# A change to a kernel

A Trainium2 kernel in raw Bass. Each change is traced through the code before it is run; then its result is given, and at the end why.

## The inputs

From the reference program:

~~~python
kernel_name = 'mk_dlrm_tower_d1_rec_r8_a25f33'
~~~

The reference program's inputs, by name, type and shape:

~~~text
dense_ctx: float32 [512, 16]
ids: int32 [512, 32]
tbl_0: float32 [125000, 64]
tbl_1: float32 [125000, 64]
tbl_2: float32 [125000, 64]
tbl_3: float32 [1250, 64]
tbl_4: float32 [1000, 64]
tbl_5: float32 [12500, 64]
tbl_6: float32 [12500, 64]
tbl_7: float32 [12500, 64]
tbl_8: float32 [1250, 64]
tbl_9: float32 [1250, 64]
tbl_10: float32 [1000, 64]
tbl_11: float32 [1250, 64]
tbl_12: float32 [1250, 64]
tbl_13: float32 [1000, 64]
tbl_14: float32 [1250, 64]
tbl_15: float32 [1250, 64]
tbl_16: float32 [1000, 64]
tbl_17: float32 [1250, 64]
tbl_18: float32 [1250, 64]
tbl_19: float32 [1000, 64]
tbl_20: float32 [1250, 64]
tbl_21: float32 [1250, 64]
tbl_22: float32 [1250, 64]
tbl_23: float32 [1250, 64]
tbl_24: float32 [1250, 64]
tbl_25: float32 [12500, 64]
tbl_26: float32 [1250, 64]
tbl_27: float32 [12500, 64]
tbl_28: float32 [12500, 64]
tbl_29: float32 [1250, 64]
tbl_30: float32 [12500, 64]
tbl_31: float32 [1250, 64]
W_top1: float32 [272, 512]
b_top1: float32 [512]
W_top2: float32 [512, 256]
b_top2: float32 [256]
W_top3: float32 [256, 1]
L0_rec_W0: float32 [128, 1024]
L0_rec_b0: float32 [128]
L0_rec_W1: float32 [128, 4096]
L0_rec_b1: float32 [128]
~~~

## The kernel

This version passes the check below.

~~~python
import concourse.bass as bass
from concourse import mybir
from contextlib import ExitStack
import numpy as np
B = 512
M = 32
D = 64
O = 128
HALF = M // 2
SHIFTS = 4
LAST = 4
QUART = HALF // 2
GRAM = QUART
OUTER, INNER, SQUARE, NEXT = 0, 16, 24, 32
NEAR = QUART * (QUART + 1) // 2
FAR = HALF
PAIRS = NEAR + 2 * FAR
COLS = PAIRS + GRAM + 1
VCOLS = NEAR + 1 + FAR
WIDE_Z = HALF + QUART
NEAR_X, FAR_X = QUART * WIDE_Z, QUART * HALF
UNIT = 32
SUB = UNIT // 2
GROUP = 8
UNITS = 4
CHUNK = UNIT * UNITS
CHUNKS = B // CHUNK
ALL = CHUNKS * UNITS
PER_GATHER = 128 // M
TILES = UNIT // PER_GATHER
NARROW = 2
BLOCKS = [(u, 2) for u in range(0, ALL - 2, 2)] + [(ALL - 2, 1), (ALL - 1, 1)]
TOP1, TOP2 = 512, 256
DENSE = 16
BANK = 512
W1_PARTS = (0, 2, 8, 16, 24, 32)
def build(nc, table, ids, base, w1t, w0p, w0x, w0g, cin_b, top1, top1d, top2, top3, b_top, dense, out):
    F32, I32 = mybir.dt.float32, mybir.dt.int32
    ALU, ACT = mybir.AluOpType, mybir.ActivationFunctionType
    with ExitStack() as ctx:
        def sb(name, cols, dt=F32):
            return ctx.enter_context(nc.sbuf_tensor(name, [128, cols], dt))
        def sem(name):
            return ctx.enter_context(nc.semaphore(name))
        def at(t, col, dims, part=0, parts=128):
            row = t[:, :].ap[0][0]
            return bass.AP(t[:, :].tensor, part * row + col, [[row, parts]] + dims)
        t_sb = sb("t_sb", 2 * COLS * CHUNK)
        coef = sb("coef", M * (NEAR_X + FAR_X))
        coef_t_at = COLS * CHUNK
        rows = sb("rows", UNITS * TILES * D)
        prod = [sb(f"prod{n}", SUB // 2 * 4 * COLS) for n in range(4)]
        xx = [sb(f"xx{n}", SUB * M) for n in range(2)]
        w1_sb = sb("w1_sb", M * O)
        w0g_sb = sb("w0g_sb", GRAM * O)
        ident = sb("ident", 128)
        stack = [sb(f"stack{n}", UNIT * n) for n in (1, 2)]
        acc_sb = [sb(f"acc_sb{n}", 2 * O) for n in range(2)]
        hid1 = [sb(f"hid1_{n}", TOP1) for n in range(2)]
        hid2 = [sb(f"hid2_{n}", TOP2) for n in range(2)]
        y_sb = sb("y_sb", B)
        cin_bias = sb("cin_bias", 4)
        top_bias = sb("top_bias", 6)
        top3_sb = sb("top3_sb", 2)
        idx = sb("idx", ALL * TILES, I32)
        cross = coef
        far_at = M * NEAR_X
        near_in, far_in = 0, 2 * 4 * (NEAR + 1)
        cross_in = far_in + 2 * 2 * 4 * FAR
        base_in = cross_in + 2 * 4 * QUART * WIDE_Z
        ids_in = base_in + idx.shape[1]
        w0p_at = coef_t_at + 128 * VCOLS
        w0x_at = w0p_at + 2 * 4 * VCOLS
        top1_at, top1d_at = 0, 2 * TOP1
        top2_at = top1d_at + TOP1
        dense_at = top2_at + 4 * TOP2
        z_at = dense_at + B
        psum = ctx.enter_context(nc.psum_tensor("psum", [128, 8 * BANK], F32))
        def bank(n, col=0, cols=BANK, part=0, parts=128):
            return psum[part:part + parts, n * BANK + col:n * BANK + col + cols]
        XT = (0, 6)
        ACC = 1
        TG = 2
        TOP = 7
        Z_BANK = [TOP] * 6 + [XT[0]] * 3
        C_BANKS = (TOP, ACC, TG, TG + 1)
        W_BANKS = (TG, TG + 1, TG + 2, TG + 3, ACC, TOP)
        ids_in_sb = sem("ids_in_sb")
        w0p_in_sb, w0x_in_sb = sem("w0p_in_sb"), sem("w0x_in_sb")
        w1_in_sb = [sem(f"w1_in_sb{n}") for n in range(len(W1_PARTS) - 1)]
        small_in_sb = sem("small_in_sb")
        top_in_sb = sem("top_in_sb")
        w0g_in_sb = sem("w0g_in_sb")
        idx_ready = sem("idx_ready")
        ident_zero, ident_ready = sem("ident_zero"), sem("ident_ready")
        gathered = [[sem(f"gathered{s}_{g}") for g in range(2)] for s in range(UNITS)]
        xt_done = sem("xt_done")
        xx_ready = sem("xx_ready")
        gram_ready = sem("gram_ready")
        prod_ready = sem("prod_ready")
        fills_ready = sem("fills_ready")
        w0_ready = sem("w0_ready")
        bias_ready = sem("bias_ready")
        t_done = sem("t_done")
        t_copied = [sem(f"t_copied{p}") for p in range(2)]
        packed = [sem(f"packed{b}") for b in range(len(BLOCKS))]
        block_done = sem("block_done")
        acc_copied = sem("acc_copied")
        z_done, z_copied = sem("z_done"), sem("z_copied")
        stack_ready = sem("stack_ready")
        u_done = sem("u_done")
        u_copied = sem("u_copied")
        fold_step = sem("fold_step")
        coef_tr = sem("coef_tr")
        coef_ready = [sem(f"coef_ready{n}") for n in range(2)]
        l1_done, l1_ready = sem("l1_done"), sem("l1_ready")
        l2_done, l2_ready = sem("l2_done"), sem("l2_ready")
        l3_done, l3_ready = sem("l3_done"), sem("l3_ready")
        stored = sem("stored")
        SLOTS = [(n, 2) for n in range(0, M, 2)]
        STEPS_W = (("near", 0), ("near", 1), ("far", 0), ("far", 1), ("near", 2), ("near", 3))
        for kind, n in STEPS_W:
            SLOTS += [(QUART * n + x, 2) for x in range(0, QUART, 2)] if kind == "near" else [(HALF * n + x, 4) for x in range(0, HALF, 4)]
        FIRST = M // 2
        V_GROUPS = -(-VCOLS // 4)
        COPIER = [n % 2 for n in range(V_GROUPS)]
        FOLD_ALL = 12
        TOP_DMAS = 6
        def wait(eng, s, n):
            if n > 0:
                eng.wait_ge(s, n)
        block = ctx.enter_context(nc.Block())
        def t_at(u):
            return u // UNITS % 2 * COLS * CHUNK + u % UNITS * UNIT
        def copier(group, p):
            return int(p == 1 and (group % 2 == 1 if 8 <= group < 4 * (ALL - 1) else group < 8 or group % 4 > 1))
        def copied(n, groups):
            return sum(copier(i, p) == n if i // 4 >= NARROW else p == n == 0 for i in range(groups) for p in range(2))
        def transpose_rows(pe, u, g):
            pe.wait_ge(gathered[u % UNITS][g], 16 * TILES // 2 * (u // UNITS + 1))
            for ready in (xx_ready, prod_ready):
                wait(pe, ready, 2 * (u - 1) + g + 1)
            for t in range(TILES // 4):
                c = (u % UNITS * TILES + TILES // 2 * g + 2 * t) * D
                last = pe.matmul(bank(XT[g], 128 * t, 128), rows[:, c:c + 2 * D], ident[:, :],
                                 is_transpose=True, start=True, stop=True)
            last.then_inc(xt_done, 1)
        def narrow_group(pe, u, v):
            g = v // 2
            p, x0 = prod[2 * (u % 2) + g], g * SUB // 2 * M
            for n in range(GROUP // 2):
                j = GROUP // 2 * (v % 2) + n
                x = x0 + j * M
                for k in range(2):
                    for e in range(2):
                        y = (4 * j + 2 * k + e) * COLS
                        for r in range(2):
                            last = pe.matmul(bank(TG + 2 * (v % 2) + r, n * COLS, COLS, 32 * (2 * e + k), M),
                                             xx[u % 2][D * r:D * (r + 1), x:x + M],
                                             p[D * r:D * (r + 1), y:y + COLS], start=True, stop=True)
            return last
        def wide_group(pe, u, v):
            g = v // 2
            p, x0 = prod[2 * (u % 2) + g], g * SUB // 2 * M
            for n in range(2):
                for i in range(2):
                    j = 4 * (v % 2) + 2 * i + n
                    x, y = x0 + j * M, 4 * j * COLS
                    for k in range(2):
                        for r in range(2):
                            last = pe.matmul(bank(TG + 2 * (v % 2) + r, 2 * n * COLS, 2 * COLS, 32 * (2 * i + k), M),
                                             xx[u % 2][D * r:D * (r + 1), x:x + M],
                                             p[D * r:D * (r + 1), y + 2 * k * COLS:y + 2 * (k + 1) * COLS],
                                             start=True, stop=True)
            return last
        def t_group(pe, u, v):
            if v % 2 == 0:
                pe.wait_ge(gram_ready, 2 * u + v // 2 + 1)
                pe.wait_ge(prod_ready, 2 * u + v // 2 + 1)
            for n in range(2):
                wait(pe, t_copied[n], copied(n, 4 * u + v - 1))
            last = (narrow_group if u < NARROW else wide_group)(pe, u, v)
            last.then_inc(t_done, 1)
        def t_half(pe, u, g):
            t_group(pe, u, 2 * g)
            t_group(pe, u, 2 * g + 1)
        def copy_t(eng, copy, n, u, v):
            if u == UNITS and v < 2:
                eng.wait_ge(coef_tr, V_GROUPS)
            if u >= 2 * UNITS:
                eng.wait_ge(block_done, (u - 2 * UNITS) // 2 + 1)
            eng.wait_ge(t_done, 4 * u + v + 1)
            if u < NARROW:
                src = at(psum, (TG + 2 * (v % 2)) * BANK, [[1, COLS], [BANK, 2], [COLS, GROUP // 2]])
                dst = at(t_sb, t_at(u) + v * GROUP // 2, [[CHUNK, COLS], [SUB, 2], [1, GROUP // 2]])
                copy(dst, src).then_inc(t_copied[n], 1)
            for p in range(2 if u >= NARROW else 0):
                if copier(4 * u + v, p) != n:
                    continue
                for e in range(2):
                    src = at(psum, (TG + 2 * (v % 2)) * BANK + e * COLS, [[1, COLS], [BANK, 2], [2 * COLS, 2]], D * p, D)
                    dst = at(t_sb, t_at(u) + v * GROUP + 4 * p, [[CHUNK, COLS], [2, 2], [1, 2]], D * e, D)
                    last = copy(dst, src)
                last.then_inc(t_copied[n], 1)
        def act_copy_t(act, u, v):
            copy_t(act, lambda o, i: act.activation(o, i, ACT.Copy), 0, u, v)
        def dve_copy_t(dve, u, v):
            copy_t(dve, dve.tensor_copy, 1, u, v)
        def act_xx(act, u, g):
            act.wait_ge(xt_done, 2 * u + g + 1)
            wait(act, t_done, 4 * (u - 2) + 2 * (g + 1))
            x0 = g * SUB // 2 * M
            act.activation(xx[u % 2][:, x0:x0 + SUB // 2 * M], bank(XT[g], 0, SUB // 2 * M), ACT.Copy).then_inc(xx_ready, 1)
        def act_gram(act, u, g):
            act.wait_ge(xx_ready, 2 * u + g + 1)
            wait(act, t_done, 4 * (u - 2) + 2 * (g + 1))
            src = at(xx[u % 2], g * SUB // 2 * M, [[GRAM, 2 * SUB], [1, GRAM]])
            dst = at(prod[2 * (u % 2) + g], PAIRS, [[COLS, 2 * SUB], [1, GRAM]])
            act.activation(dst, src, ACT.Copy).then_inc(gram_ready, 1)
        def products(dve, u, g):
            p, x, x0 = prod[2 * (u % 2) + g], xx[u % 2], g * SUB // 2 * M
            dve.wait_ge(xt_done, 2 * u + g + 1)
            dve.wait_ge(xx_ready, 2 * u + g + 1)
            wait(dve, t_done, 4 * (u - 2) + 2 * (g + 1))
            def pairs(col, out, first, a, second, b):
                return dve.tensor_tensor(at(p, col, out), at(psum, XT[g] * BANK + a, first), at(x, x0 + b, second), ALU.mult)
            pairs(OUTER, [[COLS, 2 * SUB], [4, 4], [1, 4]], [[QUART, 2 * SUB], [1, 4], [0, 4]], 0,
                  [[QUART, 2 * SUB], [0, 4], [1, 4]], 4)
            pairs(INNER, [[COLS, 2 * SUB], [4, 2], [2, 2], [1, 2]], [[QUART, 2 * SUB], [4, 2], [1, 2], [0, 2]], 0,
                  [[QUART, 2 * SUB], [4, 2], [0, 2], [1, 2]], 2)
            pairs(SQUARE, [[COLS, 2 * SUB], [1, QUART]], [[QUART, 2 * SUB], [1, QUART]], 0,
                  [[QUART, 2 * SUB], [1, QUART]], 0)
            pairs(NEXT, [[COLS, 2 * SUB], [1, 4]], [[QUART, 2 * SUB], [2, 4]], 0, [[QUART, 2 * SUB], [2, 4]], 1)
            pairs(NEAR, [[COLS, 2 * SUB], [1, 2 * FAR]], [[HALF, SUB], [1, QUART], [0, QUART]], 0,
                  [[HALF, SUB], [0, QUART], [1, QUART]], QUART).then_inc(prod_ready, 1)
        Z_HALF, Z_QUART = (QUART, 0, 0, 0), (0, HALF, HALF, HALF)
        def w_bank(n):
            return W_BANKS[n % len(W_BANKS)]
        def w_bank_free(pe, n):
            wait(pe, u_copied, n - len(W_BANKS) + 1)
        def pair_products(pe, n):
            x0, count = SLOTS[n]
            w_bank_free(pe, n)
            if n == 0:
                pe.wait_ge(w0_ready, 1)
            for x in range(x0, x0 + count):
                if x in W1_PARTS:
                    pe.wait_ge(w1_in_sb[W1_PARTS.index(x)], 16)
                last = pe.matmul(bank(w_bank(n), (x - x0) * 4 * VCOLS, 4 * VCOLS), w1_sb[:, x * O:(x + 1) * O],
                                 at(t_sb, w0p_at + x // HALF * 4 * VCOLS, [[1, 4 * VCOLS]]), start=True, stop=True)
            last.then_inc(u_done, 1)
        def near_products(pe, n):
            x0, count = SLOTS[n]
            w_bank_free(pe, n)
            if n == FIRST:
                pe.wait_ge(w0_ready, 2)
            for x in range(x0, x0 + count):
                last = pe.matmul(bank(w_bank(n), (x - x0) * NEAR_X, NEAR_X), w1_sb[:, x * O:(x + 1) * O],
                                 at(t_sb, w0x_at + x // QUART * NEAR_X, [[1, NEAR_X]]), start=True, stop=True)
            last.then_inc(u_done, 1)
        def far_products(pe, n):
            x0, count = SLOTS[n]
            w_bank_free(pe, n)
            q = x0 // QUART ^ 1
            for x in range(x0, x0 + count):
                last = pe.matmul(bank(w_bank(n), (x - x0) * FAR_X, FAR_X), w1_sb[:, x * O:(x + 1) * O],
                                 at(t_sb, w0x_at + q * NEAR_X + Z_HALF[q], [[WIDE_Z, QUART], [1, HALF]]), start=True, stop=True)
            last.then_inc(u_done, 1)
        def copy_pairs(act, n):
            act.wait_ge(u_done, n + 1)
            src = at(psum, w_bank(n) * BANK, [[4 * VCOLS, 2], [VCOLS, 4], [1, VCOLS]])
            dst = at(t_sb, coef_t_at + SLOTS[n][0], [[1, 2], [M, 4], [128, VCOLS]])
            act.activation(dst, src, ACT.Copy).then_inc(u_copied, 1)
        def copy_cross(act, n):
            x0, count = SLOTS[n]
            c, size = (x0 * NEAR_X, 2 * NEAR_X) if count == 2 else (far_at + x0 * FAR_X, 4 * FAR_X)
            act.wait_ge(u_done, n + 1)
            act.activation(cross[:, c:c + size], bank(w_bank(n), 0, size), ACT.Copy).then_inc(u_copied, 1)
        def add_cross(dve, col, block, field, dims, src, src_dims):
            dst = coef_t_at + col * 128 + M * block + field
            return dve.tensor_tensor(at(t_sb, dst, dims), at(t_sb, dst, dims), at(cross, src, src_dims), ALU.add)
        def near_parts(q):
            k, e = divmod(q, 2)
            if q in (0, 3):
                return [(0, QUART if q == 0 else 0, WIDE_Z)]
            return [(Z_HALF[q], HALF * (1 - k), HALF), (Z_QUART[q], HALF * k + QUART * (1 - e), QUART)]
        def fold_near(dve, q, second):
            YS, XS, block, x = WIDE_Z, NEAR_X, 2 * (q % 2) + q // 2, q * QUART
            for z, f, n in near_parts(q):
                def add(col, dims, x_n, y_n, strides):
                    return add_cross(dve, col, block, f, [[128 * d, c] for d, c in dims] + [[1, n]],
                                     (x + x_n) * XS + y_n * YS + z, [[d, c] for d, (_, c) in zip(strides, dims)] + [[1, n]])
                add(OUTER, [(4, 4), (1, 4)], *((4, 0, (YS, XS)) if second else (0, 4, (XS, YS))))
                for m in (0, 4):
                    add(INNER + m, [(2, 2), (1, 2)], *((m + 2, m, (YS, XS)) if second else (m, m + 2, (XS, YS))))
                last = add(NEXT, [(1, 4)], *((1, 0) if second else (0, 1)), (2 * XS + 2 * YS,))
                if not second:
                    last = add(SQUARE, [(1, QUART)], 0, 0, (XS + YS,))
            last.then_inc(fold_step, 1)
        def fold_far(dve, k, second):
            def add(col, blocks, dims, x, a, src_dims):
                block = [[M * (blocks[1] - blocks[0]), len(blocks)]]
                return add_cross(dve, NEAR + 1 + col, blocks[0], HALF * (1 - k), block + dims + [[1, HALF]],
                                 far_at + (HALF * k + x) * FAR_X + a * HALF, src_dims + [[1, HALF]])
            for half in range(1 if k == 0 else 2):
                blocks, step = ((0, 1, 2, 3), 2) if k == 0 else ((1 - half, 3 - half), 4)
                if second:
                    for n in range(2):
                        last = add(n * QUART, blocks, [[128, QUART]], QUART, 2 * half + n, [[step * HALF, len(blocks)], [FAR_X, QUART]])
                else:
                    last = add(0, blocks, [[128, FAR]], 2 * half, 0, [[step * FAR_X, len(blocks)], [HALF, FAR]])
            last.then_inc(fold_step, 1)
        def copied_w(dve, step):
            dve.wait_ge(u_copied, FIRST + 4 * (step + 1))
        def transpose_coef(pe, n):
            if n == 0:
                pe.wait_ge(fold_step, FOLD_ALL)
            if n >= 4:
                pe.wait_ge(coef_ready[COPIER[n - 4]], COPIER[:n - 3].count(COPIER[n - 4]))
            for i in range(4 * n, min(4 * n + 4, VCOLS)):
                c = coef_t_at + i * 128
                last = pe.matmul(bank(C_BANKS[n % 4], (i - 4 * n) * 128, 128), t_sb[:, c:c + 128],
                                 ident[:, :], is_transpose=True, start=True, stop=True)
            last.then_inc(coef_tr, 1)
        def copy_coef(eng, copy, n):
            c = min(4, VCOLS - 4 * n) * O
            eng.wait_ge(coef_tr, n + 1)
            copy(coef[:, 4 * n * O:4 * n * O + c], bank(C_BANKS[n % 4], 0, c)).then_inc(coef_ready[COPIER[n]], 1)
        PARTS = (0, 13, 25, NEAR + 1, VCOLS)
        T_COL = [*range(NEAR), COLS - 1, *range(NEAR, NEAR + FAR)]
        def pack(sp, b):
            u, units = BLOCKS[b]
            for n in range(2):
                wait(sp, t_copied[n], copied(n, 4 * (u + units)))
            for e in range(2):
                for k in range(2):
                    dims = [[CHUNK, FAR], [1, units * UNIT]]
                    c, p = t_at(u) + NEAR * CHUNK, 2 * M * e + HALF * (1 - k)
                    sp.dma_start(at(t_sb, c, dims, p + M * (1 - k), HALF),
                                 at(t_sb, c + FAR * CHUNK, dims, p + M * k, HALF)).then_inc(packed[b], 16)
        def contract(pe, b, part):
            u, units = BLOCKS[b]
            if part == 0:
                for n in range(2):
                    wait(pe, t_copied[n], copied(n, 4 * (u + units)))
                wait(pe, acc_copied, b)
                for i in range(GRAM):
                    contract_tile(pe, b, i, GRAM, 0, PAIRS + i, w0g_sb[:, i * O:(i + 1) * O])
            if part == 3:
                pe.wait_ge(packed[b], 4 * 16)
            for i in range(PARTS[part], PARTS[part + 1]):
                last = contract_tile(pe, b, i, VCOLS, 1, T_COL[i], coef[:, i * O:(i + 1) * O])
            if part == 3:
                last.then_inc(block_done, 1)
        def contract_tile(pe, b, i, n, half, col, w):
            u, units = BLOCKS[b]
            width = units * UNIT
            places = 128 // width
            c, j = t_at(u) + col * CHUNK, i % places * width
            return pe.matmul(bank(ACC, half * O, O, j, width), t_sb[:, c:c + width], w,
                             start=i < places, stop=i >= n - places, tile_position=(0, j))
        def copy_acc(eng, copy, b):
            eng.wait_ge(block_done, b + 1)
            wait(eng, z_done, b - 1)
            copy(acc_sb[b % 2][:, :], bank(ACC, 0, 2 * O)).then_inc(acc_copied, 1)
        def z_out(b, n):
            width = BLOCKS[b][1] * UNIT
            return bank(Z_BANK[b], 2 * O + n * width, width)
        def sum_z(pe, b):
            if b == 0:
                pe.wait_ge(stack_ready, 2)
            pe.wait_ge(acc_copied, b + 1)
            if Z_BANK[b] == TOP:
                wait(pe, l3_ready, b // 2)
            wait(pe, z_copied, b)
            for n in range(2):
                last = pe.matmul(z_out(b, n), acc_sb[b % 2][:, n * O:(n + 1) * O], stack[BLOCKS[b][1] - 1][:, :],
                                 start=True, stop=True)
            last.then_inc(z_done, 1)
        def copy_z(act, b):
            act.wait_ge(z_done, b + 1)
            u, units = BLOCKS[b]
            for n in range(2):
                last = act.activation(at(w1_sb, z_at + n * B + u * UNIT, [[1, units * UNIT]]), z_out(b, n),
                                      ACT.Identity, bias=cin_bias[:, 2 + n:3 + n])
            last.then_inc(z_copied, 1)
        END = CHUNKS - 1
        L1_LAST = [bank(TG + j, 0, CHUNK) for j in range(TOP1 // 128)]
        L2_LAST = [bank(XT[0], 0, CHUNK), bank(ACC, 0, CHUNK)]
        L3_LAST = bank(TG, 0, CHUNK, 0, 1)
        Z_BLOCKS = [sum(u < UNITS * (c + 1) for u, units in BLOCKS) for c in range(CHUNKS)]
        def l1_out(c, j):
            return L1_LAST[j] if c == END else bank(TOP, j * CHUNK, CHUNK)
        def l2_out(c, j):
            return L2_LAST[j] if c == END else bank(TOP, j * CHUNK, CHUNK)
        def l3_out(c):
            return L3_LAST if c == END else bank(TOP, 2 * CHUNK, CHUNK, 0, 1)
        def l1(pe, c):
            if c == 0:
                pe.wait_ge(top_in_sb, TOP_DMAS * 16)
            def dense_part(j):
                pe.matmul(l1_out(c, j), w1_sb[:, top1d_at + 128 * j:top1d_at + 128 * (j + 1)],
                          w1_sb[:, dense_at + c * CHUNK:dense_at + (c + 1) * CHUNK], start=True, stop=False)
            for j in range(TOP1 // 128 if c == END else 0):
                dense_part(j)
            pe.wait_ge(z_copied, Z_BLOCKS[c])
            for j in range(TOP1 // 128):
                if c < END:
                    dense_part(j)
                for n in range(2):
                    w, z = top1_at + n * TOP1 + 128 * j, z_at + n * B + c * CHUNK
                    last = pe.matmul(l1_out(c, j), w1_sb[:, w:w + 128], w1_sb[:, z:z + CHUNK], start=False, stop=(n == 1))
                if c == END or j == TOP1 // 128 - 1:
                    last.then_inc(l1_done, 1)
        def l1_relu(act, c):
            for j in range(TOP1 // 128):
                act.wait_ge(l1_done, c + 1 + (j if c == END else 0))
                act.activation(hid1[c % 2][:, j * CHUNK:(j + 1) * CHUNK], l1_out(c, j), ACT.Relu,
                               bias=top_bias[:, j:j + 1]).then_inc(l1_ready, 1)
        def l2(pe, c):
            for j in range(TOP2 // 128):
                for n in range(TOP1 // 128):
                    if j == 0 and (c == END or n == 0):
                        pe.wait_ge(l1_ready, TOP1 // 128 * c + (n + 1 if c == END else TOP1 // 128))
                    w = top2_at + n * TOP2 + 128 * j
                    last = pe.matmul(l2_out(c, j), w1_sb[:, w:w + 128], hid1[c % 2][:, n * CHUNK:(n + 1) * CHUNK],
                                     start=(n == 0), stop=(n == 3))
                if c == END or j == TOP2 // 128 - 1:
                    last.then_inc(l2_done, 1)
        def l2_relu(act, c):
            for j in range(TOP2 // 128):
                act.wait_ge(l2_done, c + 1 + (j if c == END else 0))
                act.activation(hid2[c % 2][:, j * CHUNK:(j + 1) * CHUNK], l2_out(c, j), ACT.Relu,
                               bias=top_bias[:, 4 + j:5 + j]).then_inc(l2_ready, 1)
        def l3(pe, c):
            for n in range(TOP2 // 128):
                if c == END or n == 0:
                    pe.wait_ge(l2_ready, TOP2 // 128 * c + (n + 1 if c == END else TOP2 // 128))
                last = pe.matmul(l3_out(c), top3_sb[:, n:n + 1], hid2[c % 2][:, n * CHUNK:(n + 1) * CHUNK],
                                 start=(n == 0), stop=(n == 1))
            last.then_inc(l3_done, 1)
        def copy_y(act, c):
            act.wait_ge(l3_done, c + 1)
            act.activation(y_sb[0:1, c * CHUNK:(c + 1) * CHUNK], l3_out(c), ACT.Copy).then_inc(l3_ready, 1)
        EVEN = 12
        def top_step(u, n):
            c = (u - n) // UNITS
            return c if 0 <= c < END - 1 and u == UNITS * c + n else None
        @block.sync
        def _(sp):
            sp.dma_start(at(t_sb, ids_in, [[1, idx.shape[1]]]).bitcast(I32), ids).then_inc(ids_in_sb, 16)
            sp.dma_start(at(t_sb, near_in, [[1, cross_in - near_in]]), w0p).then_inc(w0p_in_sb, 16)
            for n, (x0, x1) in enumerate(zip(W1_PARTS, W1_PARTS[1:])):
                sp.dma_start(w1_sb[:, x0 * O:x1 * O], w1t[:, x0 * O:x1 * O]).then_inc(w1_in_sb[n], 16)
            sp.dma_start(at(t_sb, cross_in, [[1, base_in - cross_in]]), w0x).then_inc(w0x_in_sb, 16)
            sp.dma_start(cin_bias[:, 0:2], cin_b).then_inc(small_in_sb, 16)
            sp.dma_start(top_bias[:, :], b_top).then_inc(small_in_sb, 16)
            sp.dma_start(w0g_sb[:, :], w0g).then_inc(w0g_in_sb, 16)
            sp.wait_ge(u_done, len(SLOTS))
            sp.dma_start(top3_sb[:, :], top3).then_inc(top_in_sb, 16)
            pack(sp, 0)
            sp.wait_ge(t_done, 4 * 3)
            sp.dma_start(w1_sb[:, top1_at:top1_at + TOP1], top1[:, 0:TOP1]).then_inc(top_in_sb, 16)
            sp.wait_ge(t_done, 4 * 4)
            sp.dma_start(w1_sb[:, top1_at + TOP1:top1_at + 2 * TOP1], top1[:, TOP1:2 * TOP1]).then_inc(top_in_sb, 16)
            pack(sp, 1)
            sp.wait_ge(t_done, 4 * 5)
            sp.dma_start(w1_sb[:, top2_at:top2_at + 4 * TOP2], top2).then_inc(top_in_sb, 16)
            sp.wait_ge(t_done, 4 * 6)
            sp.dma_start(w1_sb[:, top1d_at:top1d_at + TOP1], top1d).then_inc(top_in_sb, 16)
            sp.dma_start(w1_sb[:, dense_at:dense_at + B], dense).then_inc(top_in_sb, 16)
            for b in range(2, len(BLOCKS)):
                pack(sp, b)
            sp.wait_ge(l3_ready, CHUNKS)
            sp.dma_start(out, y_sb[0:1, :]).then_inc(stored, 16)
            sp.wait_ge(stored, 16)
        @block.gpsimd
        def _(pool):
            pool.memset(ident[:, :], 0.0).then_inc(ident_zero, 1)
            pool.wait_ge(ident_zero, 1)
            pool.affine_select(out=ident[:, :], in_=ident[:, :], compare_op=ALU.not_equal, fill=1.0, base=0,
                               pattern=[[-1, 128]], channel_multiplier=1).then_inc(ident_ready, 1)
            pool.wait_ge(idx_ready, 1)
            for u in range(ALL):
                s = u % UNITS
                for n in range(TILES):
                    if u >= UNITS and n % (TILES // 2) == 0:
                        pool.wait_ge(xt_done, 2 * (u - UNITS) + n // (TILES // 2) + 1)
                    c = (s * TILES + n) * D
                    g = u * TILES + n
                    pool.indirect_dma_start(rows[:, c:c + D], None, table[:, :],
                                            bass.IndirectOffsetOnAxis(ap=idx[:, g:g + 1], axis=0))\
                        .then_inc(gathered[s][n // (TILES // 2)], 16)
        @block.tensor
        def _(pe):
            pe.wait_ge(ident_ready, 1)
            for n in range(10):
                pe.matmul(bank(TG, 0, 128), ident[:, :], ident[:, :], start=True, stop=True)
            for n in range(FIRST):
                if n == 9:
                    transpose_rows(pe, 0, 0)
                pair_products(pe, n)
            transpose_rows(pe, 0, 1)
            for step, (kind, _) in enumerate(STEPS_W):
                for n in range(FIRST + 4 * step, FIRST + 4 * (step + 1)):
                    (near_products if kind == "near" else far_products)(pe, n)
                    if n in (FIRST + 6, FIRST + 10):
                        transpose_rows(pe, 1, (FIRST + 6, FIRST + 10).index(n))
                    if n == FIRST + 21:
                        transpose_rows(pe, 2, 0)
            pe.wait_ge(u_copied, len(SLOTS))
            pe.wait_ge(fills_ready, 1)
            for u in range(NARROW):
                t_half(pe, u, 0)
                t_half(pe, u, 1)
            transpose_rows(pe, 2, 1)
            for n in range(V_GROUPS):
                if n == C_BANKS.index(TG):
                    pe.wait_ge(t_copied[0], copied(0, 4 * NARROW - 1))
                transpose_coef(pe, n)
            for n in range(2):
                wait(pe, coef_ready[n], COPIER.count(n))
            pe.wait_ge(w0g_in_sb, 16)
            for u in range(2, EVEN):
                b = u // 2 - 1
                for g in range(2):
                    if b == 0:
                        contract(pe, b, 2 * (u % 2) + g)
                    if u < EVEN - 1:
                        transpose_rows(pe, u + 1, g)
                    t_half(pe, u, g)
                    if u == EVEN - 1:
                        transpose_rows(pe, u + 1, g)
                    if b > 0:
                        contract(pe, b, 2 * (u % 2) + g)
                    if g == 0 and top_step(u, 7) is not None:
                        l1(pe, top_step(u, 7))
                    if g == 1 and top_step(u, 7) is not None:
                        l2(pe, top_step(u, 7))
                    if g == 0 and top_step(u, 8) is not None:
                        l3(pe, top_step(u, 8))
                if u % 2 == 0 and b >= 1:
                    sum_z(pe, b - 1)
            t_half(pe, 12, 0)
            l3(pe, 1)
            contract(pe, 5, 0)
            transpose_rows(pe, 13, 0)
            sum_z(pe, 4)
            t_half(pe, 12, 1)
            contract(pe, 5, 1)
            contract(pe, 5, 2)
            transpose_rows(pe, 13, 1)
            t_half(pe, 13, 0)
            contract(pe, 5, 3)
            transpose_rows(pe, 14, 0)
            sum_z(pe, 5)
            t_half(pe, 13, 1)
            l1(pe, 2)
            transpose_rows(pe, 14, 1)
            t_half(pe, 14, 0)
            contract(pe, 6, 0)
            contract(pe, 6, 1)
            transpose_rows(pe, 15, 0)
            t_half(pe, 14, 1)
            contract(pe, 6, 2)
            transpose_rows(pe, 15, 1)
            contract(pe, 6, 3)
            t_half(pe, 15, 0)
            for part in range(4):
                contract(pe, 7, part)
            t_half(pe, 15, 1)
            sum_z(pe, 6)
            l2(pe, 2)
            contract(pe, 8, 0)
            contract(pe, 8, 1)
            sum_z(pe, 7)
            contract(pe, 8, 2)
            l3(pe, 2)
            contract(pe, 8, 3)
            sum_z(pe, 8)
            l1(pe, 3)
            l2(pe, 3)
            l3(pe, 3)
        @block.scalar
        def _(act):
            def plain(o, i):
                return act.activation(o, i, ACT.Copy)
            act.dma_start(at(t_sb, base_in, [[1, idx.shape[1]]]).bitcast(I32), base).then_inc(ids_in_sb, 16)
            for n in range(FIRST):
                if n == 9:
                    act_xx(act, 0, 0)
                    act_gram(act, 0, 0)
                copy_pairs(act, n)
            act_xx(act, 0, 1)
            act_gram(act, 0, 1)
            for n in range(FIRST, len(SLOTS)):
                if n in (FIRST + 7, FIRST + 11):
                    act_xx(act, 1, (FIRST + 7, FIRST + 11).index(n))
                    act_gram(act, 1, (FIRST + 7, FIRST + 11).index(n))
                copy_cross(act, n)
            def copies(u, g):
                act_copy_t(act, u, 2 * g)
                act_copy_t(act, u, 2 * g + 1)
            def fields_in(u, g):
                act_xx(act, u, g)
                act_gram(act, u, g)
            for u in range(NARROW):
                copies(u, 0)
                copies(u, 1)
                fields_in(2, u)
            for n in range(V_GROUPS):
                if COPIER[n] == 0:
                    copy_coef(act, plain, n)
            act.wait_ge(bias_ready, 1)
            for u in range(2, EVEN):
                if u % 2 == 0 and u >= 4:
                    copy_acc(act, plain, u // 2 - 2)
                for g in range(2):
                    if u < EVEN - 1:
                        fields_in(u + 1, g)
                        copies(u, g)
                    else:
                        copies(u, g)
                        fields_in(u + 1, g)
                    if g == 0 and top_step(u, 7) is not None:
                        l1_relu(act, top_step(u, 7))
                    if g == 1 and top_step(u, 7) is not None:
                        l2_relu(act, top_step(u, 7))
                    if g == 0 and top_step(u, 8) is not None:
                        copy_y(act, top_step(u, 8))
                if u % 2 == 0 and u >= 4:
                    copy_z(act, u // 2 - 2)
            copy_acc(act, plain, 4)
            copies(12, 0)
            copy_y(act, 1)
            fields_in(13, 0)
            copy_z(act, 4)
            copies(12, 1)
            fields_in(13, 1)
            copies(13, 0)
            copy_acc(act, plain, 5)
            fields_in(14, 0)
            copy_z(act, 5)
            copies(13, 1)
            fields_in(14, 1)
            l1_relu(act, 2)
            copies(14, 0)
            fields_in(15, 0)
            copies(14, 1)
            fields_in(15, 1)
            copy_acc(act, plain, 6)
            copies(15, 0)
            copies(15, 1)
            copy_z(act, 6)
            l2_relu(act, 2)
            copy_z(act, 7)
            copy_y(act, 2)
            copy_z(act, 8)
            l1_relu(act, 3)
            l2_relu(act, 3)
            copy_y(act, 3)
        @block.vector
        def _(dve):
            dve.wait_ge(ids_in_sb, 32)
            n = idx.shape[1]
            dve.tensor_tensor(idx[:, :], at(t_sb, ids_in, [[1, n]]).bitcast(I32),
                              at(t_sb, base_in, [[1, n]]).bitcast(I32), ALU.add).then_inc(idx_ready, 1)
            dve.wait_ge(w0p_in_sb, 16)
            for n, c, w, by in ((NEAR + 1, 0, near_in, 0), (FAR, NEAR + 1, far_in, 4 * FAR)):
                size = 4 * n * (2 if by else 1)
                last = dve.tensor_tensor(at(t_sb, w0p_at + c, [[4 * VCOLS, 2], [VCOLS, 4], [1, n]]),
                                         at(t_sb, w, [[by, 2], [n, 4], [1, n]]),
                                         at(t_sb, w + size, [[by, 2], [n, 4], [1, n]]), ALU.add)
            last.then_inc(w0_ready, 1)
            for n in range(8):
                last = dve.memset(at(prod[n // 2], COLS * (1 + SUB * (n % 2)) - 1, [[COLS, SUB]]), 1.0)
            last.then_inc(fills_ready, 1)
            dve.wait_ge(fills_ready, 1)
            products(dve, 0, 0)
            dve.wait_ge(w0x_in_sb, 16)
            n = 4 * QUART * WIDE_Z
            dve.tensor_tensor(at(t_sb, w0x_at, [[1, n]]), at(t_sb, cross_in, [[1, n]]),
                              at(t_sb, cross_in + n, [[1, n]]), ALU.add).then_inc(w0_ready, 1)
            products(dve, 0, 1)
            dve.wait_ge(ident_ready, 1)
            dve.tensor_tensor(stack[1][:, :], ident[:, 0:2 * UNIT], ident[:, 2 * UNIT:4 * UNIT], ALU.add)\
                .then_inc(stack_ready, 1)
            dve.wait_ge(stack_ready, 1)
            dve.tensor_tensor(stack[0][:, :], stack[1][:, 0:UNIT], stack[1][:, UNIT:2 * UNIT], ALU.add)\
                .then_inc(stack_ready, 1)
            dve.wait_ge(small_in_sb, 32)
            dve.tensor_scalar(cin_bias[:, 2:4], cin_bias[:, 0:2], float(D), None, ALU.mult).then_inc(bias_ready, 1)
            copied_w(dve, 0)
            fold_near(dve, 0, False)
            dve.wait_ge(fold_step, 1)
            fold_near(dve, 0, True)
            copied_w(dve, 1)
            fold_near(dve, 1, False)
            dve.wait_ge(fold_step, 3)
            fold_near(dve, 1, True)
            products(dve, 1, 0)
            products(dve, 1, 1)
            copied_w(dve, 2)
            fold_far(dve, 0, False)
            dve.wait_ge(fold_step, 5)
            fold_far(dve, 0, True)
            copied_w(dve, 3)
            fold_far(dve, 1, False)
            dve.wait_ge(fold_step, 7)
            fold_far(dve, 1, True)
            copied_w(dve, 4)
            fold_near(dve, 2, False)
            dve.wait_ge(fold_step, 9)
            fold_near(dve, 2, True)
            copied_w(dve, 5)
            fold_near(dve, 3, False)
            dve.wait_ge(fold_step, 11)
            fold_near(dve, 3, True)
            for n in range(V_GROUPS):
                if COPIER[n] == 1:
                    copy_coef(dve, dve.tensor_copy, n)
            products(dve, 2, 0)
            products(dve, 2, 1)
            for g in range(2):
                products(dve, 3, g)
                dve_copy_t(dve, 2, 2 * g + 1)
            for u in range(3, ALL - 1):
                for g in range(2):
                    dve_copy_t(dve, u, 2 * g + 1)
                    products(dve, u + 1, g)
            copy_acc(dve, dve.tensor_copy, 7)
            dve_copy_t(dve, ALL - 1, 2)
            dve_copy_t(dve, ALL - 1, 3)
            copy_acc(dve, dve.tensor_copy, 8)
def _near():
    out = np.zeros((2, 2, NEAR, 2), np.int64)
    for e in range(2):
        for k in range(2):
            at = [(a, 4 + b) for a in range(4) for b in range(4)]
            at += [(4 * n + a, 4 * n + 2 + b) for n in range(2) for a in range(2) for b in range(2)]
            at += [(h, h) for h in range(QUART)] + [(2 * h, 2 * h + 1) for h in range(4)]
            out[e, k] = np.array(at) + HALF * k + QUART * e
    return out.reshape(4, NEAR, 2)
def _far():
    out = np.zeros((2, 2, 2, FAR, 2), np.int64)
    for x_half in range(2):
        k = 1 - x_half
        for e in range(2):
            for half in range(2):
                a = QUART // 2 * e + 2 * half
                out[x_half, e, k ^ half] = [(HALF * k + a + m // QUART, HALF * k + QUART + m % QUART) for m in range(FAR)]
    return out.reshape(2, 4, FAR, 2)
def _cross():
    out = np.zeros((4, QUART, WIDE_Z, 2), np.int64)
    for q in range(4):
        other = [HALF * (1 - q // 2) + n for n in range(HALF)]
        near = [(q ^ 1) * QUART + n for n in range(QUART)]
        for y in range(QUART):
            out[q, y] = [(q * QUART + y, z) for z in (near + other if q == 0 else other + near)]
    return out
def kernel(**inputs):
    import concourse.bacc as bacc
    from concourse import mybir as _mybir
    from concourse.bass_utils import run_bass_kernel_spmd
    a = {name: np.asarray(x) for name, x in inputs.items()}
    tables = [a[f"tbl_{f}"] for f in range(M)]
    starts = np.cumsum([0] + [t.shape[0] for t in tables])[:-1].astype(np.int32)
    ids = np.concatenate([
        a["ids"][:NARROW * UNIT].reshape(NARROW, 2, TILES // 2, PER_GATHER, M).transpose(3, 4, 0, 2, 1).reshape(128, -1),
        a["ids"][NARROW * UNIT:].reshape(-1, TILES // 2, 2, 2, 2, M).transpose(2, 4, 5, 0, 1, 3).reshape(128, -1)], axis=1)
    base = np.ascontiguousarray(np.broadcast_to(np.tile(starts, PER_GATHER)[:, None], ids.shape))
    w0 = a["L0_rec_W0"].reshape(O, M, M)
    w1 = a["L0_rec_W1"].reshape(O, M, O)
    def both(at):
        return np.stack([w0[:, at[..., 0], at[..., 1]], w0[:, at[..., 1], at[..., 0]]], axis=1)
    near = _near()
    w0n = np.zeros((O, 2, 4, NEAR + 1), w0.dtype)
    w0n[..., :NEAR] = both(near)
    w0n[:, 1, :, :NEAR][:, near[..., 0] == near[..., 1]] = 0
    w0n[:, 0, 0, NEAR] = a["L0_rec_b0"]
    w0p = np.concatenate([w0n.reshape(O, -1), both(_far()).reshape(O, -1)], axis=1)
    w0x = both(_cross())
    w0g = w0.reshape(O, M, 2, 2, GRAM).transpose(3, 2, 1, 4, 0).reshape(128, GRAM * O)
    arrays = {
        "table": np.concatenate(tables, axis=0),
        "ids": ids,
        "base": base,
        "w1t": w1.transpose(2, 1, 0).reshape(O, M * O),
        "w0p": w0p,
        "w0x": w0x.reshape(O, -1),
        "w0g": w0g,
        "cin_b": np.stack([a["L0_rec_b0"], a["L0_rec_b1"]], axis=1),
        "top1": a["W_top1"][:2 * O].reshape(2, O, TOP1).transpose(1, 0, 2).reshape(O, -1),
        "top1d": np.pad(a["W_top1"][2 * O:], ((0, 128 - DENSE), (0, 0))),
        "top2": a["W_top2"].reshape(4, 128, TOP2).transpose(1, 0, 2).reshape(128, -1),
        "top3": a["W_top3"].reshape(2, 128).T,
        "b_top": np.concatenate([a["b_top1"].reshape(4, 128), a["b_top2"].reshape(2, 128)], axis=0).T,
        "dense": np.pad(a["dense_ctx"].T, ((0, 128 - DENSE), (0, 0))),
    }
    arrays = {name: np.ascontiguousarray(x) for name, x in arrays.items()}
    nc = bacc.Bacc("TRN2", target_bir_lowering=False, num_devices=1)
    args = [nc.dram_tensor(name, x.shape, _mybir.dt.from_np(x.dtype), kind="ExternalInput").ap()
            for name, x in arrays.items()]
    out = nc.dram_tensor("out", (4, B // 4), _mybir.dt.float32, kind="ExternalOutput").ap()
    build(nc, *args, out)
    r = run_bass_kernel_spmd(nc, [arrays], core_ids=[0])
    return r.results[0]["out"].reshape(B, 1)
~~~

## The check

Each version is built for the chip and then run in the instruction-level simulator with its race detector on. The run must end, and the outputs must be finite and agree with the reference within bounds. A version can fail by a data race, a semaphore race, a deadlock, NaN or inf, wrong values, a read of memory that it has not written, or a refusal by the build. The simulator fills memory that was never written with NaN and refuses most reads of bytes that still belong to an earlier tile. The race detector takes semaphore waits and drains, with what follows from them, as order. Queue order serves between TensorE's matmuls and transposes, except in the row-tile case below; on another engine it does not order a compute instruction's write after an earlier compute instruction's read, whatever the distance. It also counts as data races, when nothing orders them, two engines on one PSUM bank and 32-partition quadrant, reads included; two matmuls from different row tiles of one tiling mode into one bank and quadrant; and two Pool instructions in which different Q7 cores both read or both write the same 16 partitions, the cores being counted from each operand's start partition. A wait on an engine's compute instruction covers its earlier compute instructions. Most reads of SBUF or PSUM bytes last written under another tensor's name are refused, padding included.

## Change 1, to the kernel above

~~~diff
--- before.py
+++ after.py
@@ -132,10 +132,12 @@
         block = ctx.enter_context(nc.Block())
         def t_at(u):
             return u // UNITS % 2 * COLS * CHUNK + u % UNITS * UNIT
-        def copier(group, p):
-            return int(p == 1 and (group % 2 == 1 if 8 <= group < 4 * (ALL - 1) else group < 8 or group % 4 > 1))
+        LAST_HALF = 2 * ALL - 1
+        def copier(half, c):
+            return int(half >= 2 * NARROW and c >= (2 if half == LAST_HALF else 4 if half == LAST_HALF - 1 else 3))
         def copied(n, groups):
-            return sum(copier(i, p) == n if i // 4 >= NARROW else p == n == 0 for i in range(groups) for p in range(2))
+            halves = [n in [copier(h, c) for c in range(4)] for h in range(2 * NARROW, groups // 2)]
+            return (min(groups, 4 * NARROW) if n == 0 else 0) + sum(halves)
         def transpose_rows(pe, u, g):
             pe.wait_ge(gathered[u % UNITS][g], 16 * TILES // 2 * (u // UNITS + 1))
             for ready in (xx_ready, prod_ready):
@@ -177,35 +179,41 @@
             if v % 2 == 0:
                 pe.wait_ge(gram_ready, 2 * u + v // 2 + 1)
                 pe.wait_ge(prod_ready, 2 * u + v // 2 + 1)
-            for n in range(2):
-                wait(pe, t_copied[n], copied(n, 4 * u + v - 1))
+            for n in range(2 if u < NARROW or v % 2 == 0 else 0):
+                wait(pe, t_copied[n], copied(n, 4 * u + v - (1 if u < NARROW else 0)))
             last = (narrow_group if u < NARROW else wide_group)(pe, u, v)
             last.then_inc(t_done, 1)
         def t_half(pe, u, g):
             t_group(pe, u, 2 * g)
             t_group(pe, u, 2 * g + 1)
-        def copy_t(eng, copy, n, u, v):
-            if u == UNITS and v < 2:
+        def narrow_copy(act, u, v):
+            act.wait_ge(t_done, 4 * u + v + 1)
+            src = at(psum, (TG + 2 * (v % 2)) * BANK, [[1, COLS], [BANK, 2], [COLS, GROUP // 2]])
+            dst = at(t_sb, t_at(u) + v * GROUP // 2, [[CHUNK, COLS], [SUB, 2], [1, GROUP // 2]])
+            act.activation(dst, src, ACT.Copy).then_inc(t_copied[0], 1)
+        def wide_copy(eng, copy, n, u, g):
+            mine = [c for c in range(4) if copier(2 * u + g, c) == n]
+            if not mine:
+                return
+            if u == UNITS and g == 0:
                 eng.wait_ge(coef_tr, V_GROUPS)
             if u >= 2 * UNITS:
                 eng.wait_ge(block_done, (u - 2 * UNITS) // 2 + 1)
-            eng.wait_ge(t_done, 4 * u + v + 1)
+            eng.wait_ge(t_done, 4 * u + 2 * (g + 1))
+            for c in mine:
+                p, e = divmod(c, 2)
+                src = at(psum, TG * BANK + e * COLS, [[1, COLS], [BANK, 4], [2 * COLS, 2]], D * p, D)
+                dst = at(t_sb, t_at(u) + g * SUB + GROUP * p, [[CHUNK, COLS], [2, 4], [1, 2]], D * e, D)
+                last = copy(dst, src)
+            last.then_inc(t_copied[n], 1)
+        def act_copy_t(act, u, g):
             if u < NARROW:
-                src = at(psum, (TG + 2 * (v % 2)) * BANK, [[1, COLS], [BANK, 2], [COLS, GROUP // 2]])
-                dst = at(t_sb, t_at(u) + v * GROUP // 2, [[CHUNK, COLS], [SUB, 2], [1, GROUP // 2]])
-                copy(dst, src).then_inc(t_copied[n], 1)
-            for p in range(2 if u >= NARROW else 0):
-                if copier(4 * u + v, p) != n:
-                    continue
-                for e in range(2):
-                    src = at(psum, (TG + 2 * (v % 2)) * BANK + e * COLS, [[1, COLS], [BANK, 2], [2 * COLS, 2]], D * p, D)
-                    dst = at(t_sb, t_at(u) + v * GROUP + 4 * p, [[CHUNK, COLS], [2, 2], [1, 2]], D * e, D)
-                    last = copy(dst, src)
-                last.then_inc(t_copied[n], 1)
-        def act_copy_t(act, u, v):
-            copy_t(act, lambda o, i: act.activation(o, i, ACT.Copy), 0, u, v)
-        def dve_copy_t(dve, u, v):
-            copy_t(dve, dve.tensor_copy, 1, u, v)
+                narrow_copy(act, u, 2 * g)
+                narrow_copy(act, u, 2 * g + 1)
+            else:
+                wide_copy(act, lambda o, i: act.activation(o, i, ACT.Copy), 0, u, g)
+        def dve_copy_t(dve, u, g):
+            wide_copy(dve, dve.tensor_copy, 1, u, g)
         def act_xx(act, u, g):
             act.wait_ge(xt_done, 2 * u + g + 1)
             wait(act, t_done, 4 * (u - 2) + 2 * (g + 1))
@@ -599,8 +607,7 @@
                     act_gram(act, 1, (FIRST + 7, FIRST + 11).index(n))
                 copy_cross(act, n)
             def copies(u, g):
-                act_copy_t(act, u, 2 * g)
-                act_copy_t(act, u, 2 * g + 1)
+                act_copy_t(act, u, g)
             def fields_in(u, g):
                 act_xx(act, u, g)
                 act_gram(act, u, g)
@@ -723,14 +730,14 @@
             products(dve, 2, 1)
             for g in range(2):
                 products(dve, 3, g)
-                dve_copy_t(dve, 2, 2 * g + 1)
+                dve_copy_t(dve, 2, g)
             for u in range(3, ALL - 1):
                 for g in range(2):
-                    dve_copy_t(dve, u, 2 * g + 1)
+                    dve_copy_t(dve, u, g)
                     products(dve, u + 1, g)
             copy_acc(dve, dve.tensor_copy, 7)
-            dve_copy_t(dve, ALL - 1, 2)
-            dve_copy_t(dve, ALL - 1, 3)
+            dve_copy_t(dve, ALL - 1, 0)
+            dve_copy_t(dve, ALL - 1, 1)
             copy_acc(dve, dve.tensor_copy, 8)
 def _near():
     out = np.zeros((2, 2, NEAR, 2), np.int64)
@@ -767,7 +774,7 @@
     starts = np.cumsum([0] + [t.shape[0] for t in tables])[:-1].astype(np.int32)
     ids = np.concatenate([
         a["ids"][:NARROW * UNIT].reshape(NARROW, 2, TILES // 2, PER_GATHER, M).transpose(3, 4, 0, 2, 1).reshape(128, -1),
-        a["ids"][NARROW * UNIT:].reshape(-1, TILES // 2, 2, 2, 2, M).transpose(2, 4, 5, 0, 1, 3).reshape(128, -1)], axis=1)
+        a["ids"][NARROW * UNIT:].reshape(-1, 2, 2, 2, 2, 2, M).transpose(2, 5, 6, 0, 1, 3, 4).reshape(128, -1)], axis=1)
     base = np.ascontiguousarray(np.broadcast_to(np.tile(starts, PER_GATHER)[:, None], ids.shape))
     w0 = a["L0_rec_W0"].reshape(O, M, M)
     w1 = a["L0_rec_W1"].reshape(O, M, O)
~~~

### Trace

1. The hunks in order.
 - `copier(half, c)` and `copied` replace the per-group split. They touch `t_copied[0..1]`.
 - `t_group` waits only at even v for u >= 2, on `copied(n, 4u+v)`.
 - `copy_t` becomes `narrow_copy` and `wide_copy`. The latter reads banks TG..TG+3 (2..5) in one access and writes `t_sb`.
 - `act_copy_t` and `dve_copy_t` take a half g instead of a group v.
 - The ACT `copies` helper makes one call.
 - The DVE stream calls `dve_copy_t(u, g)` for every half. At the tail it makes two calls for u = 15.
 - The host `ids` reshape for wide units changes its sample order.

2. Constants: NEAR = 36, FAR = 16, PAIRS = 68, COLS = 77, VCOLS = 53, ALL = 16, LAST_HALF = 31. Wide halves are 4..31. `copier` gives c = 0,1,2 to ACT and c = 3 to DVE for halves 4..29. It gives all four to ACT for half 30, and c = 0,1 to ACT with c = 2,3 to DVE for half 31.

3. Do the counts agree with the increments? Narrow groups give ACT 8 increments, and `min(groups, 8)` counts 8. Each wide half gives one increment per engine that has work, through `last.then_inc(t_copied[n], 1)`. `n in [copier(h,c) ...]` counts the same. For block 0, `copied(0, 16)` is 8 + 4 = 12 and `copied(1, 16)` is 4. At the end, ACT has 8 + 28 = 36 and DVE has 27, half 30 being skipped by `if not mine: return`. For u = 0, v = 0, `groups` is -1, so the count is negative and `wait` drops it. The odd argument `copied(0, 7)` gives 7. The counts close.

4. Does PE overwrite a bank not yet copied? At u = 2, v = 0 PE waits t_copied[0] >= 8, all narrow copies. At u = 2, v = 2 it waits 9 and 1, so half 4 is fully copied. The odd v writes the other two banks and was covered by the same wait, since the copies read all four banks. Closed by `wait(pe, t_copied[n], copied(n, 4 * u + v - ...))`.

5. Are the sample positions right? In `wide_group`, j = 4(v%2) + 2i + n, the output partitions are 32(2i+k), the bank is TG + 2(v%2) + r and the column is 2nCOLS + e·COLS. The copy writes `g*SUB + 8p` + 2·(bank index) + n, which is 16g + 8i + 4(v%2) + 2r + n. The new reshape has axes g (16), 8, 4, 2, 1, M. The transpose `(2, 5, 6, 0, 1, 3, 4)` puts (8-bit, 1-bit, field) on partitions and (u, g, 4-bit, 2-bit) on columns. So tile 4g + 2(v%2) + r holds partition block 2i + n. `transpose_rows` turns tile parity into r and the partition block into the low part of j. The formulas match.

6. Are the operands legal? The source is `[[1, 77], [512, 4], [154, 2]]` on 64 partitions, three free dims. The highest column in a bank is 77 + 76 + 154 = 307, under 512. The destination has `[128, 77], [2, 4], [1, 2]`, the same shape 77×4×2. All is fp32, and the start partitions are 0 or 64. Both ACT and DVE may read PSUM and write SBUF.

7. Do two engines meet in one PSUM bank and quadrant? `p, e = divmod(c, 2)` gives c = 2 → p = 1, e = 0 and c = 3 → p = 1, e = 1. The source is `at(psum, TG * BANK + e * COLS, [[1, COLS], [BANK, 4], [2 * COLS, 2]], D * p, D)`. Both therefore read partitions 64..127, quadrants 2 and 3, of banks 2, 3, 4 and 5. They differ only in columns: 0..76 and 154..230 against 77..153 and 231..307. In halves 4..29 c = 2 is ACT's and c = 3 is DVE's. The old split gave all of one p to one engine, so partitions 0..63 and 64..127 were separate. The Trainium skill's PSUM page states that ScalarE and VectorE reads of one bank and quadrant collide even on disjoint columns.

8. Is there an order between those two reads at half 4 (u = 2, g = 0)?
 - ACT runs `fields_in(3, 0)`, then c = 0, 1, 2 after `eng.wait_ge(t_done, 10)`. Its waits are on xt_done, t_done and xx_ready. None of them is raised by the DVE copy.
 - DVE runs `products(3, 0)`, then c = 3 after the same t_done >= 10. `products(3, 0)` waits xx_ready >= 7, which ACT raises in `act_xx(3, 0)`, before its copies and not after them.
 - Each copy raises t_copied, and only PE and SP wait on that. PE's next use is `t_group(2, 2)`, which waits for both, too late to separate them.
 
 So neither read is ordered before the other. ACT doing c = 0 and 1 first shifts the time but is no order.

9. A middle trip: u = 8, g = 0, half 16. Both engines wait `block_done` >= 1 and t_done >= 34. DVE comes from `products(8, 1)`, whose xx_ready wait is met before ACT's `copies(7, 1)`. ACT c = 2 and DVE c = 3 are again free of each other. Half 30 is all ACT. Half 31 splits by p, so it is clean. The conflict is in the 26 halves between.

10. Could something stop the run earlier? The first two units use `narrow_copy` on ACT alone, with the wait and access of the old code. The coefficient phase is untouched. For half 8, `if u == UNITS and g == 0` keeps coef_tr >= 14 on both engines.

11. Does the single-buffered half deadlock? At u = 3, PE's `t_half(3, 1)` needs the half 6 copies. ACT has them after `fields_in(4, 0)`, whose transposes PE issued earlier, and DVE has them right after its previous products. In the tail, `t_half(14, 1)` needs `copies(14, 0)`, which follows `l1_relu(act, 2)`, and `l1(pe, 2)` is already issued. `t_half(15, 1)` needs `copies(15, 0)`, which follows `copy_acc(6)`, and `contract(pe, 6, 3)` came before. DVE's `copy_acc(7)` needs block 7, which PE contracts before `t_half(15, 1)`, and half 30 needs no DVE copy. No cycle appears.

12. Are the `t_sb` writes of the two engines disjoint? c = 2 writes partitions 0..63 and c = 3 writes 64..127. c = 1 writes partitions 64..127 at sample offset 0..7 while c = 3 has 8..15. They are disjoint, so SBUF holds no conflict.

13. Weighing: counts, layout, operands and liveness close. What stays open is the ScalarE read c = 2 against the VectorE read c = 3, in banks 2..5 and quadrants 2 and 3, unordered from half 4 on. The check counts reads by two engines in one bank and quadrant as a data race whatever the timing, so the forecast is a PSUM bank conflict first met at unit 2.

Verdict before the run: it fails with a data race (chance of passing: 3 in 100).

### Result

The version failed with a data race.

~~~text
PsumBankConflict: PSUM bank conflict (core 0): Activation READ(psum) and the earlier DVE READ(psum) both use PSUM bank 2, partitions 64-95, and nothing orders them: the earlier instruction is DVE instruction #121 and engine Activation is only synchronized with DVE instructions through #110.
Prior Instruction I-3622 : DVE TensorCopy wait:S[t_done]>=10 out=[dt.float32@t_sb_set+1261640:[[19712, 64], [128, 77], [1, 8]]] in=[dt.float32@psum_set+263245:[[4096, 64], [1, 77], [512, 4], [154, 2]]]  update:S[t_copied1]++1
Current Instruction I-3078 : ACT Activation out=[dt.float32@t_sb_set+72:[[19712, 64], [128, 77], [1, 8]]] in=[dt.float32@psum_set+263168:[[4096, 64], [1, 77], [512, 4], [154, 2]], 0, 1, 0] func=ActivationFunctionType.Copy  update:S[t_copied0]++1
~~~

## Trying a fix

Step 7, with step 8, found this fault: ACT I-3078 (c = 2) and DVE I-3622 (c = 3), after `t_done` >= 10, meet in bank 2, partitions 64-95. A repair must split engines by `p`, not `e`; `copier` sets this for halves 4 to 29.

~~~diff
--- before.py
+++ after.py
@@ -135,5 +135,5 @@
         LAST_HALF = 2 * ALL - 1
         def copier(half, c):
-            return int(half >= 2 * NARROW and c >= (2 if half == LAST_HALF else 4 if half == LAST_HALF - 1 else 3))
+            return int(half >= 2 * NARROW and c >= (4 if half == LAST_HALF - 1 else 2))
         def copied(n, groups):
             halves = [n in [copier(h, c) for c in range(4)] for h in range(2 * NARROW, groups // 2)]
~~~

ACT now reads only partitions 0-63 and DVE only 64-127 in every shared half, so no quadrant is common; half 30 stays on ACT. Each engine still raises `t_copied` once per wide half with work, so totals remain 36 and 27. The `t_sb` writes use sample offsets 0..7 and 8..15 of each half. The risk is a fault that the first message hid in later units or the tail; none shows in the waits. Chance of passing: 93 in 100.

The patched version passed the check.

The run confirms the split by `p`: the conflict is gone, and no second fault showed. It cannot confirm how a chip behaves, since the patched version was not run on one. The patch cures the fault without adding a wait. It gives up the three-to-one share in halves 4 to 29, now two pieces each; the four-bank copies stay. The try's sentence "A repair must split engines by `p`, not `e`" is too strict: making ScalarE wait on `t_copied[1]`, at that half's count, before c = 2 would also order the two reads, but give up their overlap.

## Why change 1 failed

The deciding rule is in the check's text and the Trainium skill's PSUM page: two engines' reads in one bank and 32-partition quadrant conflict, even at disjoint columns. Before the change `copier(group, p)` dealt whole values of p, so two engines sharing a group read different quadrants. On a chip, overlapping reads raise `PSUM_COLLISION` and mostly return wrong data, per that page; whether these would overlap in time is not shown.

The trace in hindsight. Steps 7 and 8 decided it: the shared quadrants and banks, then the missing order at half 4. Step 3 is false in part: "For block 0, `copied(0, 16)` is 8 + 4 = 12 and `copied(1, 16)` is 4". Block 0 is (0, 2), so its argument is 4·(0 + 2) = 8 and the counts are 8 and 0; 12 and 4 belong to block 1. Step 11 is also wrong in a detail: the half 6 copy does not come "right after its previous products", since the Vector stream runs `products(3, 1)`, then `dve_copy_t(2, 1)`, then `dve_copy_t(3, 0)`. The copy between waits for `t_done` >= 12, which PE raises in `t_half(2, 1)`, so no cycle follows. The finding rests on neither. The first run stopped at the conflict and left the layout and liveness claims untested. The patched version, which keeps the layout and the `t_copied` counts, ran to the end with values within bounds.

To carry over. When PSUM evacuation is divided between ScalarE and VectorE, check that any two pieces on different engines that nothing orders have no bank in common or no 32-partition quadrant in common; a split by columns inside both does not separate them.
